# Moving two of the eight input low-part splits of the first projection from the vector engine to GpSimd

A Trainium2 kernel in raw Bass, reviewed for correctness before it was run.

## The reference

~~~python
import numpy as np
import jax
import jax.numpy as jnp
def _softmax(x, axis=-1):
    return jax.nn.softmax(x, axis=axis)
def _gelu(x):
    return jax.nn.gelu(x, approximate=True)
def _silu(x):
    return jax.nn.silu(x)
def _sigmoid(x):
    return jax.nn.sigmoid(x)
def _layernorm(x, axis=-1, eps=1e-05):
    m = jnp.mean(x, axis=axis, keepdims=True)
    v = jnp.var(x, axis=axis, keepdims=True)
    return (x - m) / jnp.sqrt(v + eps)
def _scatter_add(tgt, idx, src, axis=0):
    return tgt.at[idx].add(src)
def _segment_sum(src, seg, n):
    return jax.ops.segment_sum(src, seg, n)
kernel_name = 'mk_seq_postln_d2_jaxref_r4_d4237e'
def setup_inputs(seed: int=0):
    np.random.seed(seed)
    _w = jnp.asarray
    def _L0_attn_setup():
        import jax, jax.numpy as jnp
        import numpy as np
        import math
        B, N, D, H, G = (4, 512, 256, 16, 512)
        HD = D // H
        MAX_SEQ = 512
        STRIDE = (G - 1) / max(MAX_SEQ - 1, 1)
        def _forward(x, Wqkvg, bqkvg, wave_frequency, wave_damping, wave_phase, field_coupling, Wout, bout):
            b, n, d = x.shape
            qkvg = x @ Wqkvg.T + bqkvg
            q, k, v, gate_raw = jnp.split(qkvg, 4, axis=-1)
            to_heads = lambda t: t.reshape(b, n, H, HD).transpose(0, 2, 1, 3)
            q, k, v = (to_heads(q), to_heads(k), to_heads(v))
            seq_pos = jnp.arange(n, dtype=jnp.float32)
            field_pos = jnp.clip(seq_pos * STRIDE, 0.0, G - 2)
            idx_lo = jnp.clip(field_pos.astype(jnp.int32), 0, G - 2)
            idx_hi = idx_lo + 1
            frac = jnp.clip(field_pos - idx_lo.astype(jnp.float32), 0.0, 1.0)
            w_lo = (1.0 - frac)[None, None, :, None]
            w_hi = frac[None, None, :, None]
            q_feat = jax.nn.elu(q) + 1.0
            k_feat = jax.nn.elu(k) + 1.0
            deposit = k_feat * v
            field = jnp.zeros((b, H, G, HD), deposit.dtype)
            field = field.at[:, :, idx_lo, :].add(deposit * w_lo)
            field = field.at[:, :, idx_hi, :].add(deposit * w_hi)
            t = jnp.arange(G, dtype=jnp.float32)
            alpha = jax.nn.softplus(wave_damping)[:, None]
            omega = wave_frequency[:, None]
            phi = wave_phase[:, None]
            kernels = jnp.exp(-alpha * t[None, :]) * jnp.cos(omega * t[None, :] + phi)
            kernels = kernels / jnp.clip(jnp.sum(jnp.abs(kernels), axis=1, keepdims=True), 1e-08)
            kernel_fft = jnp.fft.rfft(kernels, n=2 * G, axis=-1)
            field_fft = jnp.fft.rfft(field, n=2 * G, axis=2)
            convolved = jnp.fft.irfft(field_fft * kernel_fft[None, :, :, None], n=2 * G, axis=2)[:, :, :G, :]
            coupling = jax.nn.softmax(field_coupling, axis=-1)
            field_c = jnp.einsum('ij,bjgd->bigd', coupling, convolved)
            gathered = field_c[:, :, idx_lo, :] * w_lo + field_c[:, :, idx_hi, :] * w_hi
            wave_output = q_feat * gathered
            gate = jax.nn.sigmoid(gate_raw).reshape(b, n, H, HD).transpose(0, 2, 1, 3)
            output = (wave_output * gate).transpose(0, 2, 1, 3).reshape(b, n, d)
            return output @ Wout.T + bout
        key = jax.random.key(seed)
        ks = jax.random.split(key, 5)
        x = jax.random.normal(ks[0], (B, N, D), jnp.float32)
        Wqkvg = jax.random.normal(ks[1], (4 * D, D), jnp.float32) * 0.02
        Wqkvg = Wqkvg.at[3 * D:].set(0.0)
        bqkvg = jnp.concatenate([jnp.zeros(3 * D, jnp.float32), jnp.full((D,), 2.0, jnp.float32)])
        wave_frequency = jnp.linspace(0.3, 4.0, H, dtype=jnp.float32)
        wave_damping = jnp.linspace(-3.0, 0.5, H, dtype=jnp.float32)
        wave_phase = jnp.linspace(0.0, math.pi, H, dtype=jnp.float32)
        field_coupling = jnp.eye(H, dtype=jnp.float32) + jax.random.normal(ks[2], (H, H), jnp.float32) * 0.01
        Wout = jax.random.normal(ks[3], (D, D), jnp.float32) * 0.02
        bout = jnp.zeros(D, jnp.float32)
        return dict(x=x, Wqkvg=Wqkvg, bqkvg=bqkvg, wave_frequency=wave_frequency, wave_damping=wave_damping, wave_phase=wave_phase, field_coupling=field_coupling, Wout=Wout, bout=bout)
    _L0_attn_in = _L0_attn_setup()
    def _L0_ffn_setup():
        import jax, jax.numpy as jnp
        import numpy as np
        BLOCK = 16
        _GRID = jnp.array([0.0, 0.5, 1.0, 1.5, 2.0, 3.0, 4.0, 6.0], dtype=jnp.float32)
        _MID = jnp.array([0.25, 0.75, 1.25, 1.75, 2.5, 3.5, 5.0], dtype=jnp.float32)
        def fp4_quant_dequant(x):
            shape = x.shape
            xb = x.reshape(shape[:-1] + (shape[-1] // BLOCK, BLOCK))
            scale = jnp.max(jnp.abs(xb), axis=-1, keepdims=True) / 6.0
            scale = jnp.maximum(scale, jnp.float32(1e-12))
            xn = xb / scale
            idx = jnp.searchsorted(_MID, jnp.abs(xn))
            q = _GRID[idx] * jnp.sign(xn) * scale
            return q.reshape(shape)
        def fp4_linear(x, w):
            xq = fp4_quant_dequant(x)
            wq = fp4_quant_dequant(w)
            return jnp.einsum('bsk,nk->bsn', xq, wq)
        key = jax.random.key(seed)
        k1, k2, k3, k4 = jax.random.split(key, 4)
        H, I = (256, 704)
        x = jax.random.normal(k1, (4, 1024, H), dtype=jnp.float32)
        w_gate = jax.random.normal(k2, (I, H), dtype=jnp.float32) * 0.02
        w_up = jax.random.normal(k3, (I, H), dtype=jnp.float32) * 0.02
        w_down = jax.random.normal(k4, (H, I), dtype=jnp.float32) * 0.02
        return {'x': x, 'w_gate': w_gate, 'w_up': w_up, 'w_down': w_down}
    _L0_ffn_in = _L0_ffn_setup()
    def _L1_attn_setup():
        import jax, jax.numpy as jnp
        import numpy as np
        B, N, DIM_IN, DIM_INNER, DIM_OUT, WINDOW = (4, 1024, 256, 256, 256, 128)
        key = jax.random.key(seed)
        k1, k2, k3, k4 = jax.random.split(key, 4)
        x = jax.random.normal(k1, (B, N, DIM_IN), dtype=jnp.float32)
        w_qkv = jax.random.normal(k2, (DIM_IN, 3 * DIM_INNER), dtype=jnp.float32) / np.sqrt(DIM_IN)
        w_out = jax.random.normal(k3, (DIM_INNER, DIM_OUT), dtype=jnp.float32) / np.sqrt(DIM_INNER)
        b_out = jax.random.normal(k4, (DIM_OUT,), dtype=jnp.float32) * 0.01
        return {'x': x, 'w_qkv': w_qkv, 'w_out': w_out, 'b_out': b_out}
    _L1_attn_in = _L1_attn_setup()
    def _L1_ffn_setup():
        import jax, jax.numpy as jnp
        import numpy as np
        TOP_K = 2
        EPS = 1e-20
        key = jax.random.key(seed)
        ks = jax.random.split(key, 8)
        B, S, H, E, D = (4, 512, 256, 8, 512)
        s = 0.02
        return {'x': jax.random.normal(ks[0], (B, S, H), dtype=jnp.float32), 'Wr': jax.random.normal(ks[1], (H, E), dtype=jnp.float32) * s, 'Wg': jax.random.normal(ks[2], (E, H, D), dtype=jnp.float32) * s, 'Wu': jax.random.normal(ks[3], (E, H, D), dtype=jnp.float32) * s, 'Wd': jax.random.normal(ks[4], (E, D, H), dtype=jnp.float32) * s, 'Sg': jax.random.normal(ks[5], (H, D), dtype=jnp.float32) * s, 'Su': jax.random.normal(ks[6], (H, D), dtype=jnp.float32) * s, 'Sd': jax.random.normal(ks[7], (D, H), dtype=jnp.float32) * s}
    _L1_ffn_in = _L1_ffn_setup()
    _d = {'L0_attn_x': _L0_attn_in['x'], 'L0_attn_Wqkvg': _L0_attn_in['Wqkvg'], 'L0_attn_bqkvg': _L0_attn_in['bqkvg'], 'L0_attn_wave_frequency': _L0_attn_in['wave_frequency'], 'L0_attn_wave_damping': _L0_attn_in['wave_damping'], 'L0_attn_wave_phase': _L0_attn_in['wave_phase'], 'L0_attn_field_coupling': _L0_attn_in['field_coupling'], 'L0_attn_Wout': _L0_attn_in['Wout'], 'L0_attn_bout': _L0_attn_in['bout'], 'L0_ffn_w_gate': _L0_ffn_in['w_gate'], 'L0_ffn_w_up': _L0_ffn_in['w_up'], 'L0_ffn_w_down': _L0_ffn_in['w_down'], 'L1_attn_w_qkv': _L1_attn_in['w_qkv'], 'L1_attn_w_out': _L1_attn_in['w_out'], 'L1_attn_b_out': _L1_attn_in['b_out'], 'L1_ffn_Wr': _L1_ffn_in['Wr'], 'L1_ffn_Wg': _L1_ffn_in['Wg'], 'L1_ffn_Wu': _L1_ffn_in['Wu'], 'L1_ffn_Wd': _L1_ffn_in['Wd'], 'L1_ffn_Sg': _L1_ffn_in['Sg'], 'L1_ffn_Su': _L1_ffn_in['Su'], 'L1_ffn_Sd': _L1_ffn_in['Sd']}
    _x0 = _d['L0_attn_x']
    _d['L0_attn_x'] = jax.random.normal(jax.random.fold_in(jax.random.key(seed), 1), (4, 1024, 256), dtype=_x0.dtype)
    del _x0
    return _d
def reference(L0_attn_x, L0_attn_Wqkvg, L0_attn_bqkvg, L0_attn_wave_frequency, L0_attn_wave_damping, L0_attn_wave_phase, L0_attn_field_coupling, L0_attn_Wout, L0_attn_bout, L0_ffn_w_gate, L0_ffn_w_up, L0_ffn_w_down, L1_attn_w_qkv, L1_attn_w_out, L1_attn_b_out, L1_ffn_Wr, L1_ffn_Wg, L1_ffn_Wu, L1_ffn_Wd, L1_ffn_Sg, L1_ffn_Su, L1_ffn_Sd):
    def _L0_attn_ref(x, Wqkvg, bqkvg, wave_frequency, wave_damping, wave_phase, field_coupling, Wout, bout):
        import jax, jax.numpy as jnp
        import numpy as np
        import math
        B, N, D, H, G = (4, 512, 256, 16, 512)
        HD = D // H
        MAX_SEQ = 512
        STRIDE = (G - 1) / max(MAX_SEQ - 1, 1)
        def _forward(x, Wqkvg, bqkvg, wave_frequency, wave_damping, wave_phase, field_coupling, Wout, bout):
            b, n, d = x.shape
            qkvg = x @ Wqkvg.T + bqkvg
            q, k, v, gate_raw = jnp.split(qkvg, 4, axis=-1)
            to_heads = lambda t: t.reshape(b, n, H, HD).transpose(0, 2, 1, 3)
            q, k, v = (to_heads(q), to_heads(k), to_heads(v))
            seq_pos = jnp.arange(n, dtype=jnp.float32)
            field_pos = jnp.clip(seq_pos * STRIDE, 0.0, G - 2)
            idx_lo = jnp.clip(field_pos.astype(jnp.int32), 0, G - 2)
            idx_hi = idx_lo + 1
            frac = jnp.clip(field_pos - idx_lo.astype(jnp.float32), 0.0, 1.0)
            w_lo = (1.0 - frac)[None, None, :, None]
            w_hi = frac[None, None, :, None]
            q_feat = jax.nn.elu(q) + 1.0
            k_feat = jax.nn.elu(k) + 1.0
            deposit = k_feat * v
            field = jnp.zeros((b, H, G, HD), deposit.dtype)
            field = field.at[:, :, idx_lo, :].add(deposit * w_lo)
            field = field.at[:, :, idx_hi, :].add(deposit * w_hi)
            t = jnp.arange(G, dtype=jnp.float32)
            alpha = jax.nn.softplus(wave_damping)[:, None]
            omega = wave_frequency[:, None]
            phi = wave_phase[:, None]
            kernels = jnp.exp(-alpha * t[None, :]) * jnp.cos(omega * t[None, :] + phi)
            kernels = kernels / jnp.clip(jnp.sum(jnp.abs(kernels), axis=1, keepdims=True), 1e-08)
            kernel_fft = jnp.fft.rfft(kernels, n=2 * G, axis=-1)
            field_fft = jnp.fft.rfft(field, n=2 * G, axis=2)
            convolved = jnp.fft.irfft(field_fft * kernel_fft[None, :, :, None], n=2 * G, axis=2)[:, :, :G, :]
            coupling = jax.nn.softmax(field_coupling, axis=-1)
            field_c = jnp.einsum('ij,bjgd->bigd', coupling, convolved)
            gathered = field_c[:, :, idx_lo, :] * w_lo + field_c[:, :, idx_hi, :] * w_hi
            wave_output = q_feat * gathered
            gate = jax.nn.sigmoid(gate_raw).reshape(b, n, H, HD).transpose(0, 2, 1, 3)
            output = (wave_output * gate).transpose(0, 2, 1, 3).reshape(b, n, d)
            return output @ Wout.T + bout
        return _forward(x, Wqkvg, bqkvg, wave_frequency, wave_damping, wave_phase, field_coupling, Wout, bout)
    def _L0_ffn_ref(x, w_gate, w_up, w_down):
        import jax, jax.numpy as jnp
        import numpy as np
        BLOCK = 16
        _GRID = jnp.array([0.0, 0.5, 1.0, 1.5, 2.0, 3.0, 4.0, 6.0], dtype=jnp.float32)
        _MID = jnp.array([0.25, 0.75, 1.25, 1.75, 2.5, 3.5, 5.0], dtype=jnp.float32)
        def fp4_quant_dequant(x):
            shape = x.shape
            xb = x.reshape(shape[:-1] + (shape[-1] // BLOCK, BLOCK))
            scale = jnp.max(jnp.abs(xb), axis=-1, keepdims=True) / 6.0
            scale = jnp.maximum(scale, jnp.float32(1e-12))
            xn = xb / scale
            idx = jnp.searchsorted(_MID, jnp.abs(xn))
            q = _GRID[idx] * jnp.sign(xn) * scale
            return q.reshape(shape)
        def fp4_linear(x, w):
            xq = fp4_quant_dequant(x)
            wq = fp4_quant_dequant(w)
            return jnp.einsum('bsk,nk->bsn', xq, wq)
        gate = fp4_linear(x, w_gate)
        y = fp4_linear(x, w_up)
        h = jax.nn.silu(gate) * y
        return fp4_linear(h, w_down)
    def _L1_attn_ref(x, w_qkv, w_out, b_out):
        import jax, jax.numpy as jnp
        import numpy as np
        B, N, DIM_IN, DIM_INNER, DIM_OUT, WINDOW = (4, 1024, 256, 256, 256, 128)
        b, n, _ = x.shape
        w = WINDOW
        scale = DIM_INNER ** (-0.5)
        qkv = jnp.einsum('bnd,de->bne', x, w_qkv)
        q, k, v = jnp.split(qkv, 3, axis=-1)
        nw = n // w
        win = lambda t: t.reshape(b, nw, w, DIM_INNER)
        q, k, v = (win(q), win(k), win(v))
        kp = jnp.pad(k, ((0, 0), (1, 0), (0, 0), (0, 0)))
        k2 = jnp.concatenate([kp[:, :-1], kp[:, 1:]], axis=2)
        v2 = k2
        sim = jnp.einsum('bwid,bwjd->bwij', q, k2) * scale
        i, j = (w, 2 * w)
        mask = jnp.triu(jnp.ones((i, j), dtype=bool), j - i + 1)
        mask_value = -jnp.finfo(sim.dtype).max
        sim = jnp.where(mask[None, None], mask_value, sim)
        attn = jax.nn.softmax(sim, axis=-1)
        out = jnp.einsum('bwij,bwjd->bwid', attn, v2)
        out = out.reshape(b, n, DIM_INNER)[:, :n]
        return jnp.einsum('bnd,de->bne', out, w_out) + b_out
    def _L1_ffn_ref(x, Wr, Wg, Wu, Wd, Sg, Su, Sd):
        import jax, jax.numpy as jnp
        import numpy as np
        TOP_K = 2
        EPS = 1e-20
        B, S, H = x.shape
        T = B * S
        xt = x.reshape(T, H)
        scores = jax.nn.softmax(xt @ Wr, axis=-1)
        topk_w, topk_idx = jax.lax.top_k(scores, TOP_K)
        topk_w = topk_w / (topk_w.sum(axis=-1, keepdims=True) + EPS)
        g = jax.nn.silu(jnp.einsum('th,ehd->etd', xt, Wg))
        u = jnp.einsum('th,ehd->etd', xt, Wu)
        out_all = jnp.einsum('etd,edh->eth', g * u, Wd)
        tok = jnp.arange(T)[:, None]
        gathered = out_all[topk_idx, tok, :]
        out = jnp.sum(gathered * topk_w[..., None], axis=1).reshape(B, S, H)
        shared = jax.nn.silu(x @ Sg) * (x @ Su) @ Sd
        return out + shared
    x = L0_attn_x
    x = _layernorm(x + _L0_attn_ref(x, L0_attn_Wqkvg, L0_attn_bqkvg, L0_attn_wave_frequency, L0_attn_wave_damping, L0_attn_wave_phase, L0_attn_field_coupling, L0_attn_Wout, L0_attn_bout), axis=-1)
    x = _layernorm(x + _L0_ffn_ref(x, L0_ffn_w_gate, L0_ffn_w_up, L0_ffn_w_down), axis=-1)
    x = _layernorm(x + _L1_attn_ref(x, L1_attn_w_qkv, L1_attn_w_out, L1_attn_b_out), axis=-1)
    x = _layernorm(x + _L1_ffn_ref(x, L1_ffn_Wr, L1_ffn_Wg, L1_ffn_Wu, L1_ffn_Wd, L1_ffn_Sg, L1_ffn_Su, L1_ffn_Sd), axis=-1)
    return x
_drawn_inputs = setup_inputs
def setup_inputs(seed=0):
    import zlib
    import numpy as np
    out = dict(_drawn_inputs(seed))
    spreads = {'L0_attn_bout': (0.0, 0.1)}
    factors = {'L1_attn_b_out': 6.247,
     'L1_ffn_Wr': 3.867,
     'L1_ffn_Wg': 3.368,
     'L1_ffn_Wu': 3.339,
     'L1_ffn_Wd': 3.336,
     'L1_ffn_Sg': 3.046,
     'L1_ffn_Su': 3.006,
     'L1_ffn_Sd': 3.026}
    for name, (base, spread) in spreads.items():
        noise = np.random.default_rng([zlib.crc32(name.encode()), seed]).standard_normal(out[name].shape)
        drawn = base * np.exp(spread * noise) if base else spread * noise
        out[name] = jnp.asarray(drawn.astype(out[name].dtype))
    for name, factor in factors.items():
        out[name] = (out[name] * factor).astype(out[name].dtype)
    return out
~~~

## The kernel before

This version passed the check below.

Parts that the change does not touch are left out, as marked.

~~~python
import concourse.bass as bass
from concourse import mybir
from contextlib import ExitStack
F32 = mybir.dt.float32
F32R = mybir.dt.float32r
BF16, F16 = mybir.dt.bfloat16, mybir.dt.float16
U32, U16 = mybir.dt.uint32, mybir.dt.uint16
ALU = mybir.AluOpType
ACT = mybir.ActivationFunctionType
AX = mybir.AxisListType
P = 128
B, N, D = 4, 1024, 256
T = B * N
NT = T // P
TB = N // P
KD = D // P
NCH = T // 512
CH = 512
HEADS, G = 16, 512
HD = D // HEADS
LAST = G - 2
EPS = 1e-5
SCALE = D ** -0.5
TWO_PI = 6.2831850
ROUND = 12582912.0
C_ID, C_IOTA, C_CAUSAL, C_CHAN = 0, 128, 640, 896
C_HALF = 912
C_EPS = 920
C_TRI, C_ONE, C_DOWN = 928, 1056, 1184
C_TOKEN = 1192
C_END = 1224
FF = 704
FFP = 768
FT = FFP // P
E = 8
EH = 512
EW = 2 * KD * EH + EH // P * D
SLOT = 2 * EW
NE = 2 * NT + E - 1
TOKEN_0 = T // 2
DIRECT = 6
GROUPS = ((DIRECT, 8),) + tuple((i, min(i + 4, NE)) for i in range(8, NE, 4))
STAGES = 6
PARTS = 2 * (2 * KD * EH + EH // P * D) // (2 * D)
SLOTS = 3
AHEAD = 2
RX = 6
ORDER = ((0, 1, 6, 7, 4, 5, 2, 3), (4, 5, 2, 3, 0, 1, 6, 7))
COLUMN = (0, 1, 6, 7, 2, 3, 4, 5)
FEATURE = ((1, 5, 3), (3, 5, 1))
NP = NT // 2
EARLY_AT = 76 * 1024
TOP = 133 * 1024
BLK = 16
BELOW_ONE = 1 - 2.0 ** -24
MAGIC = 1.0625 * 2.0 ** 22
XB, HB = 2 * D // BLK, 2 * FF // BLK
def wait(eng, sem, n):
    if not isinstance(n, int) or n > 0:
        eng.wait_ge(sem, n)
def order(c):
    return (0, 1, 4, 5, 2, 3, 6, 7) if c == 2 else ORDER[c % 2]
# ... lines 63 to 68 left out
def build(nc, cst, xT, x, wqkvgT, wave_cols, bias_cols, coupling_rows, woutT, bout, wgu_rows, wd_rows, wqk_T, wo_rows, bo, wr, experts, out):
    ctx = ExitStack()
    with ctx:
# ... lines 72 to 80 left out
        def sem(name):
            return ctx.enter_context(nc.semaphore(name))
        arena = ctx.enter_context(nc.sbuf_tensor("arena", [P, 206 * 1024 // 4], F32))
        base = nc.sbuf_base - 206 * 1024
        PS = ctx.enter_context(nc.psum_tensor("PS", [P, 8, 512], F32))
        X = sb("X", [P, NT, D])
        C = sb("C", [P, C_END])
# ... lines 88 to 93 left out
        XS = nc.dram_tensor("tokens_by_expert", [NE * P, D], F32).ap()
        XD = nc.dram_tensor("tokens", [T, D], F32).ap()
        XTD = nc.dram_tensor("tokens_transposed", [NCH, P, KD, CH], F32).ap()
        YS = nc.dram_tensor("expert_outputs", [NE * P, D], F32).ap()
        ld_b2 = sem("ld_b2")
        WQh, WQl = sb("WQh", [P, KD, 4 * D], F32R), sb("WQl", [P, KD, 4 * D], F32R)
        xraw = sb("xraw", [P, 2, KD, CH])
        xh, xl = sb("xh", [P, 2, KD, CH], F32R), sb("xl", [P, 2, KD, CH], F32R)
        eq, rq, eg, ek, rk = (sb(n, [P, 2, CH]) for n in ("eq", "rq", "eg", "ek", "rk"))
        qf, kf = sb("qf", [P, 2, CH]), sb("kf", [P, 2, CH])
        features_end = place["at"]
        MC = sb("MC", [P, KD, D])
        we = [sb("we_0", [P, 2 * FFP])]
        QG = sb("QG", [P, KD, 2, N])
        DEP = sb("DEP", [P, KD, CH])
        dsum = sb("dsum", [P, KD, 2])
        cosA, sinA, cosB, sinB = (sb(n, [P, KD, CH]) for n in ("cosA", "sinA", "cosB", "sinB"))
        F1, F2, S1, S2 = (sb(n, [P, KD, CH]) for n in ("F1", "F2", "S1", "S2"))
        Y = sb("Y", [P, KD, CH])
        y_end = place["at"]
# ... lines 114 to 139 left out
        WD = sb("WD", [P, FT, D])
# ... lines 141 to 159 left out
        (ld_b, q_scaled, q_sized, q_grid, wq_b, wt, wt_hi, wt_lo, xq_n, xq_m, xq_a, xq_b, xt, xt_hi, xt_lo, gu, hs_done, hq_b, ht, ht_hi,
         down, b_sum, b_mv, b_rs, b_ln, up_) = (sem("b_" + n) for n in (
            "ld", "q_scaled", "q_sized", "q_grid", "wq_b", "wt", "wt_hi", "wt_lo", "xq_n", "xq_m", "xq_a", "xq_b", "xt", "xt_hi", "xt_lo",
            "gu", "hs_done", "hq_b", "ht", "ht_hi", "down", "sum", "mv", "rs", "ln", "up"))
# ... lines 164 to 180 left out
        (c_ld, c_whi, c_wlo, c_wp, c_xt, c_xhi, c_xlo, c_y, c_yhi, c_ylo, c_z, c_zhi, c_zlo, c_sim, c_max,
         c_exp, c_pt, c_phi, c_plo, c_pv, c_res, c_bias, c_mv, c_rs, c_ln) = (sem("c_" + n) for n in (
            "ld", "whi", "wlo", "wp", "xt", "xhi", "xlo", "y", "yhi", "ylo", "z", "zhi", "zlo", "sim", "max",
            "exp", "pt", "phi", "plo", "pv", "res", "bias", "mv", "rs", "ln"))
# ... lines 185 to 228 left out
        tile_of, row_of = sb("tile_of", [P, NT, 2, 2], F16), sb("row_of", [P, NT, 2, 2], F16)
        bigt = sb("bigt", [P, NE + 1, E])
        past, third = sb("past", [P, NE + 1]), sb("third", [P, NE + 1])
        columns = sb("columns", [P, P], F16)
        sco, oh1 = sb("sco", [P, NT, E]), sb("oh1", [P, NT, E])
        tokens = sb("tokens", [P, NT, 4], F16)
        assert place["at"] <= slot_at + 8 * SLOT
        place["at"] = slot_at
        gathered = [sb(f"gathered{c}", [P, 2, 4, D]) for c in range(NCH)]
        mv4 = sb("mv4", [P, NCH, 4, 2])
        rstd4, nmr4 = sb("rstd4", [P, NCH, 4]), sb("nmr4", [P, NCH, 4])
        pause = sb("pause", [P, NT, 2, 28])
        d_rt, d_rx = sem("d_rt"), sem("d_rx")
        (d_ld, d_xhi, d_xlo, d_lg, d_max, d_exp, d_oh, d_pre, d_raw, d_shi, d_slo, d_gu, d_si,
         d_hb, d_hhi, d_hlo, d_dn, d_add, d_xe0, d_xe1, e_t, e_xhi, e_xlo, e_gu, e_si, e_hb, e_ht, e_hhi, e_hlo, e_dn, e_y,
         e_st0, e_st1, w_ready, d_mv, d_rs, d_ln) = (sem("d_" + n) for n in (
            "ld", "xhi", "xlo", "lg", "max", "exp", "oh", "pre", "raw", "shi", "slo", "gu", "si",
            "hb", "hhi", "hlo", "dn", "add", "xe0", "xe1", "et", "exhi", "exlo", "egu", "esi", "ehb", "eht", "ehhi", "ehlo",
            "edn", "ey", "est0", "est1", "wready", "mv", "rs", "ln"))
        d_gr = [sem("d_gathered" + str(i)) for i in range(NCH)]
        d_gr_last, d_mv_last, d_rs_last, d_ln_last = (sem("d_" + n + "_last") for n in ("gr", "mv", "rs", "ln"))
        x_kept, d_tile, d_row, d_table, d_token_of, d_stage0, d_stage1, d_rows, d_row0, d_row1, d_last = (
            sem("d_" + n) for n in ("x_kept", "tile", "row", "table", "token_of", "stage0", "stage1", "rows", "row0", "row1", "last"))
        d_stage = (d_stage0, d_stage1)
        stages = [even_rows[:, i] for i in range(2)]
        stages += [t[:, 2 * i:2 * i + 2].rearrange("p a (b d) -> p (a b) d", d=D).bitcast(F32) for t in (Hh, Hl) for i in range(2)]
        d_xe, e_st = (d_xe0, d_xe1), (e_st0, e_st1)
        d_raw2 = sem("d_raw_on")
        xt_kept, d_lx, p_dev, high_part = (sem("d_" + n) for n in ("xt_kept", "lx", "p_dev", "high_part"))
        (ld_c, ld_wq, ld_wc, ld_x, ld_wo, ld_cp, ld_x0, ld_x1, s_out) = (
            sem(n) for n in ("ld_c", "ld_wq", "ld_wc", "ld_x", "ld_wo", "ld_cp", "ld_x0", "ld_x1", "s_out"))
        ld_xc = (ld_x0, ld_x1)
        (wq_hi, wq_lo, x_hi, x_lo, proj, act_q, dve_a, dve_v, act_s, dve_s, turns_done, pe_s) = (
            sem(n) for n in ("wq_hi", "wq_lo", "x_hi", "x_lo", "proj", "act_q", "dve_a", "dve_v",
                             "act_s", "dve_s", "turns_done", "pe_s"))
        (mix_set, kernel_set, mix_scaled, y_sum, coup, wave0, w_tail, oproj, ob_rows, ln_sum, ln_done) = (
            sem(n) for n in ("mix_set", "kernel_set", "mix_scaled", "y_sum", "coup", "wave0", "w_tail",
                             "oproj", "ob_rows", "ln_sum", "ln_done"))
        mv_done, rs_done, act_g, act_k = sem("mv_done"), sem("rs_done"), sem("act_g"), sem("act_k")
        weights = []
        for g in range(6):
            hi, lo = ((WGh[:, g], WGl[:, g]) if g < 4 else
                      (WD[:, 3 * (g - 4):3 * (g - 3)].rearrange("p a c -> p (a c)"), None))
            bank = 6 if g < 4 else 5
            weights.append((hi, lo, PS[:, bank:bank + 2].rearrange("p a c -> p (a c)")[:, 0:FFP]))
        BANK = (6, 4) + (6, 0) * ((NCH - 2) // 2)
        def down_parts(c, j):
            return 2 * AHEAD + 5 * (c - AHEAD) + (j + 1 if j < 3 else 5)
        TABLES = ((cosA, sinA, F2), (cosB, sinB, S2))
        block = ctx.enter_context(nc.Block())
        @block.sync
        def _(sp):
            sp.dma_start(wraw[:], wqkvgT).then_inc(ld_wq, 16)
            for h in range(2):
                sp.dma_start(xraw[:, h], xT[:, :, h * CH:(h + 1) * CH]).then_inc(ld_xc[h], 16)
            sp.dma_start(woraw[:], woutT).then_inc(ld_wo, 16)
            sp.dma_start(ob[:], bout.partition_broadcast(2)).then_inc(ld_wo, 16)
            sp.wait_ge(x_hi, 1)
            sp.wait_ge(x_lo, 1)
            sp.dma_start(xraw[:, 0], xT[:, :, 2 * CH:3 * CH]).then_inc(ld_xc[0], 16)
            sp.dma_start(X[:], x).then_inc(ld_x, 16)
            sp.wait_ge(x_hi, 2)
            sp.wait_ge(x_lo, 2)
            sp.dma_start(xraw[:, 1], xT[:, :, 3 * CH:4 * CH]).then_inc(ld_xc[1], 16)
            sp.dma_start(we[0][:], wgu_rows[:, 0]).then_inc(ld_b, 16)
            sp.dma_start(we[1][:], wgu_rows[:, 1]).then_inc(ld_b, 16)
            with sp.Fori(2, B) as b:
                for h in range(2):
                    sp.wait_ge(x_hi, 2 * b + h - 1)
                    sp.wait_ge(x_lo, 2 * b + h - 1)
                    sp.dma_start(xraw[:, h], xT[:, :, bass.ds((2 * b + h) * CH, CH)]).then_inc(ld_xc[h], 16)
            sp.wait_ge(proj, 8 * 2 * B)
            sp.dma_start(wrow[:], wd_rows).then_inc(ld_b2, 16)
            sp.wait_ge(ln_done, B)
            sp.dma_start(cw[:, 0:2], wqk_T).then_inc(c_ld, 16)
            sp.dma_start(cw[:, 2], wo_rows).then_inc(c_ld, 16)
            sp.dma_start(ob2[:], bo.partition_broadcast(P)).then_inc(c_ld, 16)
# ... lines 306 to 312 left out
            def transposed_kept(c):
                sp.wait_ge(d_rx, c + 1)
                sp.dma_start(XTD[c], rx[:, c % RX]).then_inc(xt_kept, 16)
            with sp.Fori(0, NCH - 1) as c:
                rows_kept(c)
            sp.wait_ge(d_lg, 1)
# ... lines 319 to 325 left out
            def store(i, h):
                sp.wait_ge(e_y, i + 1)
                sp.dma_start(YS[bass.ds(i * P, P)], ye[:, h]).then_inc(e_st[h], 16)
            with sp.Fori(0, NE // 2) as r:
                for h in range(2):
                    store(2 * r + h, h)
# ... lines 332 to 341 left out
        def _(act):
# ... lines 343 to 349 left out
            def split_x(b, h):
                act.wait_ge(ld_xc[h], 16 * (b + 1))
                wait(act, proj, 8 * (2 * b + h - 1))
                act.activation(xh[:, h], xraw[:, h], ACT.Copy).then_inc(x_hi, 1)
            split_x(0, 0)
            split_x(0, 1)
# ... lines 356 to 378 left out
            def next_high(b, h):
                if b < B - 1:
                    act.wait_ge(ld_xc[h], 16 * (b + 2))
                    act.wait_ge(proj, 8 * (2 * b + h + 1))
                    act.activation(xh[:, h], xraw[:, h], ACT.Copy).then_inc(x_hi, 1)
            def features(b, h):
                for j in order(2 * b + h):
# ... lines 386 to 521 left out
            attention_normalise(3)
            with act.Fori(2, NP // 2 - 1) as r:
                step(2 * r, 0)
                step(2 * r + 1, 1)
# ... lines 526 to 612 left out
            act.activation(hi_of[2], raw_of[2][:], ACT.Copy).then_inc(d_shi, 1)
            with act.Fori(1, B - 1) as b:
                for h in range(2):
                    step_chunk(2 * b + h, h)
# ... lines 617 to 684 left out
            for i in range(1, 5):
                tile(i, i % 2, groups=1 if i == 3 else None)
            with act.Fori(0, NE // 4 - 2) as g:
                for i in range(5, 9):
                    tile(4 * g + i, i % 2, groups=g + 2 if i == 5 else None)
            act.wait_ge(d_rows, 16 * len(GROUPS))
            load_rows(AHEAD)
            for i in range(4 * (NE // 4) - 3, NE):
                tile(i, i % 2, final=i == NE - 1)
                if i == NE - 3:
                    x_high_late(AHEAD)
            h_high_e(NE - 1, 0)
            for c in range(AHEAD, NCH - 1):
                shared(c)
            shared(7, chunks=((), (), ((0, 0, 4),), ((1, 0, 4),)))
            for c in range(2, NCH - 1):
                normalise(c, 0, 4)
            normalise(NCH - 1, 0, 2)
            act.wait_ge(d_rs_last, 1)
            at = 4 * (NCH - 1) + 2
            act.activation(X[:, at], X[:, at], ACT.Identity, scale=rstd4[:, NCH - 1, 2:3], bias=nmr4[:, NCH - 1, 2:3]).then_inc(d_ln_last, 1)
        @block.gpsimd
        def _(pool):
            pool.memset(zrow[:], 0.0)
            pool.wait_ge(ld_c, 16)
            pool.wait_ge(dve_s, 2)
            pool.tensor_tensor(cpe[:], cpe[:], cs[:, 2].unsqueeze(2).to_broadcast([P, KD, HEADS]), ALU.mult)
            pool.drain()
            for m in range(KD):
                pool.tensor_tensor(QG[:, m, 1, CH:CH + D].rearrange("p (j d) -> p j d", d=HD),
                                   cpe[:, m].unsqueeze(2).to_broadcast([P, HEADS, HD]),
                                   C[:, C_CHAN:C_CHAN + HD].unsqueeze(1).to_broadcast([P, HEADS, HD]),
                                   ALU.mult).then_inc(mix_set, 1)
            def inverse_deviation(b):
                pool.wait_ge(mv_done, b + 1)
                wait(pool, ln_done, b)
                pool.tensor_tensor(rstd[:], mv[:, :, 1], C[:, C_EPS:C_EPS + TB], ALU.add)
                pool.tensor_tensor(nmr[:], zrow[:, 0:TB], mv[:, :, 0], ALU.subtract)
                pool.drain()
                pool.tensor_tensor(rstd[:], rstd[:], C[:, C_HALF:C_HALF + TB], ALU.pow)
                pool.drain()
                pool.tensor_tensor(nmr[:], nmr[:], rstd[:], ALU.mult).then_inc(rs_done, 1)
            with pool.Fori(1, B - 1) as b:
                inverse_deviation(b - 1)
            def dequantise(dst, x_, s_, n, done):
                pool.tensor_tensor(dst.rearrange("p (b e) -> p b e", e=BLK), x_.rearrange("p (b e) -> p b e", e=BLK),
                                   s_.unsqueeze(2).to_broadcast([P, n // BLK, BLK]), ALU.mult).then_inc(done, 1)
            def x_grid(u, par):
                pool.wait_ge(xq_a, u + 1)
                wait(pool, xt, u)
                dequantise(bq[:], bx[:, par], qsc[:, par, 0:XB], 2 * D, xq_b)
            x_grid(0, 0)
            pool.wait_ge(y_sum, B + 2)
            pool.memset(hq[:, :, :, FF:], 0.0)
            def h_grid(v, par):
                pool.wait_ge(q_grid, v + 4)
                wait(pool, ht, 2 * v - 2)
                for i in range(2):
                    half = slice(i * FF, (i + 1) * FF)
                    dequantise(hq[:, par, i, 0:FF], hx[:, par, half],
                               qsc[:, 1 - par, XB + i * FF // BLK:XB + (i + 1) * FF // BLK], FF, hq_b)
            def deviation(v, par):
                pool.wait_ge(b_mv, v + 1)
                wait(pool, b_ln, v - 1)
                pool.tensor_tensor(brs[:, par], bmv[:, par, :, 1], C[:, C_EPS:C_EPS + 2], ALU.add)
                pool.tensor_tensor(bnm[:, par], zrow[:, 0:2], bmv[:, par, :, 0], ALU.subtract)
                pool.drain()
                pool.tensor_tensor(brs[:, par], brs[:, par], C[:, C_HALF:C_HALF + 2], ALU.pow)
                pool.drain()
                pool.tensor_tensor(bnm[:, par], bnm[:, par], brs[:, par], ALU.mult).then_inc(b_rs, 1)
            def step(u, par):
                if live(u, -1, NP - 2):
                    x_grid(u + 2, par)
                if live(u, 3, NP + 3):
                    deviation(u - 3, 1 - par)
                if live(u, 1, NP + 1):
                    h_grid(u - 1, 1 - par)
            step(-1, 1)
            step(0, 0)
            pool.wait_ge(q_grid, 3)
            dequantise(wrow[:], wq1[:], wsc[:], 2 * FFP, wq_b)
            inverse_deviation(B - 2)
            step(1, 1)
            step(2, 0)
            inverse_deviation(B - 1)
            step(3, 1)
            with pool.Fori(2, NP // 2 - 1) as r:
                step(2 * r, 0)
                step(2 * r + 1, 1)
# ... lines 774 to 776 left out
            def add_bias(c, h):
                pool.wait_ge(c_xt, c + 1)
                rows = X[:, bass.ds(4 * c, 4)]
                pool.tensor_tensor(rows, rows, ob2[:, :].unsqueeze(1).to_broadcast([P, 4, D]), ALU.add).then_inc(c_bias, 1)
            def deviation2(c, h):
                pool.wait_ge(c_mv, c + 1)
# ... lines 783 to 802 left out
            step_chunk(1, 1)
            with pool.Fori(1, B - 1) as b:
                for h in range(2):
                    step_chunk(2 * b + h, h)
            for c in range(NCH - 2, NCH + 1):
                step_chunk(c, c % 2)
            def split_expert(e):
                n = (e + 2) % SLOTS
                hi, lo, raw = (t.rearrange("p (n d) -> p n d", d=D) for t in (hi_of[n], lo_of[n], raw_of[n][:]))
                pool.tensor_tensor(hi, raw, zrow[:, :].unsqueeze(1).to_broadcast([P, EW // D, D]), ALU.add)
                pool.drain()
                pool.tensor_tensor(lo, raw, hi.bitcast(F32), ALU.subtract).then_inc(w_ready, 1)
            def split_part(e, n):
                place_, half, cols = (e + 2) % SLOTS, n % 2, slice(n // 2 * 2 * D, (n // 2 + 1) * 2 * D)
                hi, lo, raw = (t[:, cols].rearrange("p (n d) -> p n d", d=D) for t in (hi_of[place_], lo_of[place_], raw_of[place_]))
                if half == 0:
                    pool.tensor_tensor(hi, raw, zrow[:, :].unsqueeze(1).to_broadcast([P, 2, D]), ALU.add).then_inc(high_part, 1)
                else:
                    pool.wait_ge(high_part, PARTS // 2 * (e - 2) + n // 2 + 1)
# ... lines 822 to 884 left out
            def deviation4(n, first, end, strips=slice(0, 4), done=d_rs):
                chunks, width = slice(first, end), strips.stop - strips.start
                eps, half = (C[:, at:at + width].unsqueeze(1).to_broadcast([P, end - first, width]) for at in (C_EPS, C_HALF))
                zeros = zrow[:, 0:width].unsqueeze(1).to_broadcast([P, end - first, width])
                pool.tensor_tensor(rstd4[:, chunks, strips], mv4[:, chunks, strips, 1], eps, ALU.add)
                pool.tensor_tensor(nmr4[:, chunks, strips], zeros, mv4[:, chunks, strips, 0], ALU.subtract).then_inc(p_dev, 1)
# ... lines 891 to 910 left out
        def _(dve):
            def split_low(b, h):
                dve.wait_ge(x_hi, 2 * b + h + 1)
                dve.tensor_tensor(xl[:, h], xraw[:, h], xh[:, h].bitcast(F32), ALU.subtract).then_inc(x_lo, 1)
            def weight_low(k):
                dve.wait_ge(wq_hi, k + 1)
# ... lines 917 to 925 left out
            dve.tensor_scalar(sm[:, 13], sm[:, 7], ROUND, ROUND, ALU.add, ALU.subtract)
            split_low(0, 0)
            dve.wait_ge(ld_cp, 16)
            dve.tensor_reduce(cs[:, 0], cpl[:], AX.X, ALU.max, negate=True).then_inc(dve_s, 1)
# ... lines 930 to 954 left out
            dve.drain()
            dve.tensor_scalar(F2[:], Wv[:, 0, :, 0:CH], ROUND, None, ALU.add)
            for m in range(KD):
                dve.tensor_scalar(S1[:, m], Wv[:, 0, m, 0:CH], sm[:, 17, m:m + 1], None, ALU.add)
            dve.tensor_tensor(sm[:, 9], sm[:, 9], sm[:, 10], ALU.add)
            dve.tensor_tensor(sm[:, 10], sm[:, 10], sm[:, 1], ALU.mult)
            dve.drain()
            dve.scalar_tensor_tensor(F2[:], F2[:], ROUND, Wv[:, 0, :, 0:CH], ALU.subtract, ALU.subtract)
            dve.tensor_scalar(S2[:], S1[:], ROUND, None, ALU.add)
            dve.reciprocal(sm[:, 9], sm[:, 9])
            dve.tensor_tensor(sm[:, 22], sm[:, 22], sm[:, 10], ALU.add)
            dve.drain()
            dve.scalar_tensor_tensor(S2[:], S2[:], ROUND, S1[:], ALU.subtract, ALU.subtract)
            dve.tensor_tensor(sm[:, 19], sm[:, 19], sm[:, 9], ALU.mult)
            split_low(0, 1)
            dve.drain()
            for cos_, _, turns in TABLES:
# ... lines 972 to 989 left out
            def values(c):
                for m in range(KD):
                    dve.wait_ge(proj, 8 * c + order(c).index(6 + m) + 1)
                    if c % 2 == 0:
                        dve.scalar_tensor_tensor(DEP[:, m], PS[:, 6 + m], bc[:, 4 + m:5 + m], kf[:, m],
                                                 ALU.add, ALU.mult).then_inc(dve_v, 1)
                    else:
                        dve.scalar_tensor_tensor(kf[:, m], PS[:, 6 + m], bc[:, 4 + m:5 + m], kf[:, m],
                                                 ALU.add, ALU.mult, accum_out=dsum[:, m, 0:1]).then_inc(dve_v, 1)
            def half(b, par, h):
                c = 2 * b + h
                if h == 0:
                    queries(c)
                    keys(c)
                else:
                    keys(c)
                    queries(c)
                gated(c, par)
                values(c)
                dve.drain()
            half(0, 0, 0)
            split_low(1, 0)
            def mix_scale():
                dve.wait_ge(act_s, 17)
                dve.tensor_scalar(sm[:, 12], sm[:, 12], 1e-8, None, ALU.max)
                dve.drain()
                dve.reciprocal(sm[:, 12], sm[:, 12])
                dve.drain()
                for k in range(KD):
                    dve.tensor_scalar(MC[:, k], MC[:, k], sm[:, 12, k:k + 1], 0.5, ALU.mult, ALU.mult).then_inc(mix_scaled, 1)
            def recurrences(tables=0):
                dve.tensor_tensor(F1[:], DEP[:], cosA[:], ALU.mult)
                dve.tensor_tensor(F2[:], DEP[:], sinA[:], ALU.mult)
                dve.drain()
                for m in range(KD):
                    dve.tensor_tensor_scan(S1[:, m], sm[:, 18, m:m + 1].to_broadcast([P, CH]), F1[:, m], 0.0, ALU.mult, ALU.add)
                wait(dve, act_s, tables)
                for m in range(KD):
                    dve.tensor_tensor_scan(S2[:, m], sm[:, 18, m:m + 1].to_broadcast([P, CH]), F2[:, m], 0.0, ALU.mult, ALU.add)
            def rotate():
                dve.drain()
                dve.tensor_tensor(F1[:], S1[:], cosB[:], ALU.mult)
                dve.tensor_tensor(F2[:], S2[:], sinB[:], ALU.mult)
                dve.drain()
                dve.tensor_tensor(Y[:], F1[:], F2[:], ALU.add).then_inc(y_sum, 1)
            def conv(b):
                dve.drain()
                dve.tensor_tensor(dsum[:, :, 0:1], dsum[:, :, 0:1], DEP[:, :, G - 1:G], ALU.add)
                dve.drain()
                dve.tensor_tensor(DEP[:, :, LAST:LAST + 1], DEP[:, :, LAST:LAST + 1], dsum[:, :, 0:1], ALU.add)
                dve.drain()
                recurrences()
                residual(b - 1)
                rotate()
            def conv_last_column():
                last, before, spare = (slice(i, i + 1) for i in (LAST, LAST - 1, LAST + 1))
                dve.drain()
                dve.tensor_tensor(dsum[:, :, 0:1], dsum[:, :, 0:1], DEP[:, :, G - 1:G], ALU.add)
                for S in (S1, S2):
                    dve.tensor_tensor(S[:, :, spare], S[:, :, before], sm[:, 18].unsqueeze(2), ALU.mult)
                dve.drain()
                dve.tensor_tensor(DEP[:, :, last], DEP[:, :, last], dsum[:, :, 0:1], ALU.add)
                dve.drain()
                dve.tensor_tensor(F1[:, :, last], DEP[:, :, last], cosA[:, :, last], ALU.mult)
                dve.tensor_tensor(F2[:, :, last], DEP[:, :, last], sinA[:, :, last], ALU.mult)
                dve.drain()
                for S, F in ((S1, F1), (S2, F2)):
                    dve.tensor_tensor(S[:, :, last], S[:, :, spare], F[:, :, last], ALU.add)
                dve.drain()
                dve.tensor_tensor(F1[:, :, last], S1[:, :, last], cosB[:, :, last], ALU.mult)
                dve.tensor_tensor(F2[:, :, last], S2[:, :, last], sinB[:, :, last], ALU.mult)
                dve.drain()
                dve.tensor_tensor(Y[:, :, last], F1[:, :, last], F2[:, :, last], ALU.add).then_inc(y_sum, 1)
            def wave_ahead(b, par):
                for m in range(KD):
                    dve.wait_ge(coup, coupled(b) + m + 1)
                    dve.tensor_tensor(Wv[:, par, m, 0:LAST], PS[:, m, 0:LAST], QG[:, m, par, 0:LAST], ALU.mult).then_inc(wave0, 1)
# ... lines 1067 to 1091 left out
            def over_scale(x_, src, inv, done):
                dve.scalar_tensor_tensor(blocks(x_), blocks(src), BELOW_ONE, inv.unsqueeze(2).to_broadcast([P, inv.shape[1], BLK]),
                                         ALU.mult, ALU.mult).then_inc(done, 1)
            def to_grid(x_, m_, done):
# ... lines 1096 to 1120 left out
                scales(wes[:, g], wei[:])
                over_scale(we[g][:], we[g][:], wei[:], q_scaled)
            def early_dequantised(g):
                dve.drain()
                dve.tensor_tensor(blocks(we[g][:]), blocks(we[g][:]), wes[:, g].unsqueeze(2).to_broadcast([P, 2 * FFP // BLK, BLK]),
                                  ALU.mult).then_inc(wq_b, 1)
            def weights_low(g):
                dve.wait_ge(wt_hi, g + 1)
                dve.tensor_tensor(weights[g][1], weights[g][2], weights[g][0].bitcast(F32), ALU.subtract).then_inc(wt_lo, 1)
            dve.wait_ge(act_s, 9)
            recurrences(tables=2 * KD + 7)
            keys(1)
            dve.drain()
            values(1)
            for m in range(KD):
                dve.wait_ge(act_s, 14 + m)
                dve.tensor_tensor(Wv[:, 0, m, 0:CH], Wv[:, 0, m, 0:CH], cosB[:, m], ALU.mult).then_inc(kernel_set, 1)
            rotate()
            queries(1)
            gated(1, 0)
            mix_scale()
            conv_last_column()
            split_low(1, 1)
            dve.wait_ge(ld_wo, 32)
            dve.tensor_copy(onr[:], C[0:2, C_ONE:C_ONE + P])
            dve.tensor_copy(obr[:, 1], ob[:])
            dve.drain()
            dve.tensor_tensor(obr[:, 0], ob[:], obr[:, 1].bitcast(F32), ALU.subtract)
            dve.drain()
            dve.tensor_copy(obr[0:1, 0], ob[0:1, :]).then_inc(ob_rows, 1)
            half(1, 1, 0)
            wave_ahead(0, 0)
            split_low(2, 0)
            early_largest(0)
            wave_last_column(0)
            early_scaled(0)
            half(1, 1, 1)
            conv(1)
            split_low(2, 1)
            dve.wait_ge(q_sized, 1)
            to_grid(we[0][:], wm[:], q_grid)
            early_dequantised(0)
            half(2, 0, 0)
            split_low(3, 0)
            wave(1, 1)
            early_largest(1)
            early_scaled(1)
            half(2, 0, 1)
            conv(2)
            split_low(3, 1)
            half(3, 1, 0)
            wave(2, 0)
            recurrences()
            rotate()
            half(3, 1, 1)
            conv_last_column()
            wave_ahead(3, 1)
            residual(2, 0, 2)
            dve.wait_ge(q_sized, 2)
            to_grid(we[1][:], wm[:], q_grid)
            weights_low(0)
            residual(2, 2, 4)
            wave_last_column(3)
            dve.wait_ge(ln_done, 1)
            x_largest(0, 0)
            scales(qsc[:, 0, 0:XB], qinv[:, 0:XB])
            x_scaled(0, 0)
            early_dequantised(1)
            weights_low(1)
            x_to_grid(0, 0)
            weights_low(2)
            residual(3)
            weights_low(3)
            def x_low(u, par):
                dve.wait_ge(xt_hi, u + 1)
                dve.tensor_tensor(bxl[:, par].rearrange("p t k c -> p (t k c)"), PS[:, 4],
                                  bxh[:, par].rearrange("p t k c -> p (t k c)").bitcast(F32), ALU.subtract).then_inc(xt_lo, 1)
            def residual(v):
                wait(dve, b_rs, v - 1)
                dve.wait_ge(down, 2 * v + 2)
                rows = X[:, bass.ds(2 * v, 2)]
                dve.tensor_tensor(rows, PS[:, 7].rearrange("p (t d) -> p t d", d=D), rows, ALU.add).then_inc(b_sum, 1)
            def statistics(v, par):
                dve.drain()
                for i in range(2):
                    dve.bn_stats(st6[:, i], X[:, 2 * v + i])
                dve.drain()
                for i in range(2):
# ... lines 1209 to 1260 left out
            dve.wait_ge(ln_done, B)
            with dve.Fori(3, NP // 2 - 1) as r:
                step(2 * r, 0)
                step(2 * r + 1, 1)
# ... lines 1265 to 1296 left out
            def masked(c):
                for w in range(2):
# ... lines 1299 to 1301 left out
                    dve.tensor_tensor(sc[:, 2 * w:2 * w + 2], PS[:, 4 + w].rearrange("p (a c) -> p a c", a=2),
                                      C[:, C_CAUSAL:C_CAUSAL + 2 * P].unsqueeze(1).to_broadcast([P, 2, 2 * P]), ALU.add)
                    dve.drain()
                    dve.tensor_reduce(sneg[:, 2 * w:2 * w + 2], sc[:, 2 * w:2 * w + 2], AX.X, ALU.max, negate=True).then_inc(c_max, 1)
# ... lines 1306 to 1345 left out
            for c in range(2):
                step(c, c % 2)
            with dve.Fori(1, B - 1) as b:
                for h in range(2):
                    step(2 * b + h, h)
# ... lines 1351 to 1358 left out
            def each(v):
                return v.unsqueeze(2).to_broadcast([P, NT, E])
            def every(v):
                return v.unsqueeze(1).to_broadcast([P, NT, E])
            def pairs(v, n):
                return v.rearrange("p (n d) -> p n d", d=2).unsqueeze(1).to_broadcast([P, n, v.shape[1] // 2, 2])
            def doubled(v, n):
                return v.rearrange("p t j d -> p (t j) d").unsqueeze(2).to_broadcast([P, v.shape[1] * 2, n, 2])
            def twice(v):
                return v.rearrange("p t j -> p (t j)").unsqueeze(2).to_broadcast([P, 2 * NT, 2])
            dve.tensor_copy(columns[:], C[:, C_IOTA:C_IOTA + P])
            dve.tensor_copy(tokens[:], C[:, C_TOKEN:C_TOKEN + NT].unsqueeze(2).to_broadcast([P, NT, 4]))
            dve.tensor_copy(tri[:], C[:, C_TRI:C_TRI + P])
            dve.tensor_copy(ones[:], C[:, C_ONE:C_ONE + P])
# ... lines 1373 to 1443 left out
            dve.tensor_copy(cum_tiles[:], r8[2][:])
            dve.tensor_tensor(bigt[:], r8[2][:].unsqueeze(1).to_broadcast([P, NE + 1, E]),
                              C[:, C_IOTA:C_IOTA + NE + 1].unsqueeze(2).to_broadcast([P, NE + 1, E]), ALU.is_le)
            hidden(1, 0)
            dve.drain()
# ... lines 1449 to 1562 left out
            tile(2, 0)
            with dve.Fori(1, (NE - 5) // 2) as r:
                tile(2 * r + 1, 1)
                tile(2 * r + 2, 0)
# ... lines 1567 to 1593 left out
        def _(pe):
# ... lines 1595 to 1598 left out
            def project(b, h, blocks=slice(0, 8)):
                c = 2 * b + h
                pe.wait_ge(x_hi, c + 1)
                for j in order(c)[blocks]:
                    o = COLUMN[j]
# ... lines 1604 to 1615 left out
                    for k in range(KD):
                        pe.matmul(PS[:, j], WQh[:, k, cols], xh[:, h, k], start=k == 0, stop=False)
                    for k in range(KD):
                        if j == order(0)[0] and c == 0:
                            pe.wait_ge(wq_lo, k + 1)
                        pe.matmul(PS[:, j], WQl[:, k, cols], xh[:, h, k], start=False, stop=False)
                    if j == order(c)[0]:
                        pe.wait_ge(x_lo, c + 1)
                    for k in range(KD):
                        mm = pe.matmul(PS[:, j], WQh[:, k, cols], xl[:, h, k], start=False, stop=k == KD - 1)
                    mm.then_inc(proj, 1)
            def couple(b, c, first=0, end=CH):
# ... lines 1628 to 1633 left out
            def out_bias(c):
# ... lines 1635 to 1637 left out
                for i in range(TB // 2):
                    pe.matmul(PS[:, 2 + i].rearrange("p (t d) -> p t d", d=D), onr[:], obr[:, 0].unsqueeze(1).to_broadcast([2, 2, D]),
                              start=True, stop=False)
            def out_project(b, first=0, end=TB):
# ... lines 1642 to 1758 left out
            step(3, 1)
            with pe.Fori(2, NP // 2 - 1) as r:
                step(2 * r, 0)
                step(2 * r + 1, 1)
# ... lines 1763 to 2004 left out
            tile(4, 0, at)
            with pe.Fori(2, (NE - 5) // 2) as r:
                at = tile(2 * r + 1, 1)
                tile(2 * r + 2, 0, at)
# ... lines 2009 to 2024 left out
OUT_SHAPE = (P, NT, D)
def constants():
    import numpy as np
    c = np.zeros((P, C_END), np.float32)
    c[:, C_ID:C_ID + P] = np.eye(P)
# ... lines 2030 to 2040 left out
def layout(**a):
    import numpy as np
    def by_channel(w):
        return np.ascontiguousarray(w.reshape(-1, P, w.shape[-1]).transpose(1, 0, 2))
# ... lines 2045 to 2074 left out
def kernel(**inputs):
    import numpy as np
    import concourse.bacc as bacc
    from concourse.bass_utils import run_bass_kernel_spmd
    nc = bacc.Bacc("TRN2", target_bir_lowering=False, num_devices=1)
    arrays = {name: np.ascontiguousarray(a) for name, a in layout(**inputs).items()}
    args = [nc.dram_tensor(name, a.shape, mybir.dt.from_np(a.dtype), kind="ExternalInput").ap() for name, a in arrays.items()]
    y = nc.dram_tensor("y", OUT_SHAPE, F32, kind="ExternalOutput").ap()
# ... lines 2083 to 2086 left out
~~~

## The change

The projection multiplies each input chunk as a float32r high part plus a float32r low part, and the vector engine has been computing every low part. The change gives the low parts of chunks 5 and 7 to GpSimd, which is almost idle in this phase, to shorten the vector engine's path. A new semaphore, `scanned`, counts the first S2 scan of each recurrence, so that GpSimd starts its split at a chosen point in the convolution of batches 1 and 2. The GpSimd loop over `inverse_deviation` is unrolled so that each split comes before one deviation.

~~~diff
--- before.py
+++ after.py
@@ -263,8 +263,9 @@
                              "act_s", "dve_s", "turns_done", "pe_s"))
         (mix_set, kernel_set, mix_scaled, y_sum, coup, wave0, w_tail, oproj, ob_rows, ln_sum, ln_done) = (
             sem(n) for n in ("mix_set", "kernel_set", "mix_scaled", "y_sum", "coup", "wave0", "w_tail",
                              "oproj", "ob_rows", "ln_sum", "ln_done"))
+        scanned = sem("scanned")
         mv_done, rs_done, act_g, act_k = sem("mv_done"), sem("rs_done"), sem("act_g"), sem("act_k")
         weights = []
         for g in range(6):
             hi, lo = ((WGh[:, g], WGl[:, g]) if g < 4 else
@@ -723,10 +724,17 @@
                 pool.drain()
                 pool.tensor_tensor(rstd[:], rstd[:], C[:, C_HALF:C_HALF + TB], ALU.pow)
                 pool.drain()
                 pool.tensor_tensor(nmr[:], nmr[:], rstd[:], ALU.mult).then_inc(rs_done, 1)
-            with pool.Fori(1, B - 1) as b:
-                inverse_deviation(b - 1)
+            def split_low(c):
+                pool.wait_ge(x_hi, c + 1)
+                pool.tensor_tensor(xl[:, c % 2], xraw[:, c % 2], xh[:, c % 2].bitcast(F32), ALU.subtract).then_inc(x_lo, 1)
+            pool.wait_ge(scanned, 2)
+            split_low(5)
+            inverse_deviation(0)
+            pool.wait_ge(scanned, 3)
+            split_low(7)
+            inverse_deviation(1)
             def dequantise(dst, x_, s_, n, done):
                 pool.tensor_tensor(dst.rearrange("p (b e) -> p b e", e=BLK), x_.rearrange("p (b e) -> p b e", e=BLK),
                                    s_.unsqueeze(2).to_broadcast([P, n // BLK, BLK]), ALU.mult).then_inc(done, 1)
             def x_grid(u, par):
@@ -1024,9 +1032,11 @@
                 for m in range(KD):
                     dve.tensor_tensor_scan(S1[:, m], sm[:, 18, m:m + 1].to_broadcast([P, CH]), F1[:, m], 0.0, ALU.mult, ALU.add)
                 wait(dve, act_s, tables)
                 for m in range(KD):
-                    dve.tensor_tensor_scan(S2[:, m], sm[:, 18, m:m + 1].to_broadcast([P, CH]), F2[:, m], 0.0, ALU.mult, ALU.add)
+                    scan = dve.tensor_tensor_scan(S2[:, m], sm[:, 18, m:m + 1].to_broadcast([P, CH]), F2[:, m], 0.0, ALU.mult, ALU.add)
+                    if m == 0:
+                        scan.then_inc(scanned, 1)
             def rotate():
                 dve.drain()
                 dve.tensor_tensor(F1[:], S1[:], cosB[:], ALU.mult)
                 dve.tensor_tensor(F2[:], S2[:], sinB[:], ALU.mult)
@@ -1155,9 +1165,8 @@
             wave_last_column(0)
             early_scaled(0)
             half(1, 1, 1)
             conv(1)
-            split_low(2, 1)
             dve.wait_ge(q_sized, 1)
             to_grid(we[0][:], wm[:], q_grid)
             early_dequantised(0)
             half(2, 0, 0)
@@ -1166,9 +1175,8 @@
             early_largest(1)
             early_scaled(1)
             half(2, 0, 1)
             conv(2)
-            split_low(3, 1)
             half(3, 1, 0)
             wave(2, 0)
             recurrences()
             rotate()
~~~

## The check

The check is the build for the chip, then a run in the instruction-level simulator with its race detector on. The run must end, and the outputs must be finite and agree with the reference within bounds. The ways it can end:

A. it passes
B. a data race: two accesses to the same memory (SBUF, PSUM or DRAM) that nothing orders, a PSUM bank conflict among them
C. a semaphore race: a wait that different increments can meet, or an increment or clear that is not ordered with a wait and can change what the wait sees
D. deadlock or hang: instructions wait on each other for ever, whether the build finds the cycle, the simulator stops, or the run times out
E. NaN or inf turns up in an output or on the way
F. wrong values: finite, but they differ from the reference by more than the check allows
G. a read of memory that was never written or still holds another tile's data, or an access out of bounds
H. the build refuses the kernel: no space, an operand or instruction that the hardware rules do not allow, or a check of the builder such as low-precision accumulation
I. the chip stops the program with an error

## The review, before the run

**Counts.** `x_lo` still gets eight increments. DVE gives chunks 0, 1, 2, 3, 4 and 6, and Pool gives 5 and 7. `scanned` rises once per `recurrences` call: 1 in the opening call, 2 in `conv(1)`, 3 in `conv(2)`, 4 for batch 3. Pool's waits for 2 and 3 therefore name `conv(1)` and `conv(2)`. The unrolled `inverse_deviation(0)` and `(1)` equal the two trips of the old `Fori(1, B - 1)`.

**Data into Pool's split.** `pool.wait_ge(x_hi, c + 1)` is the guard DVE used.
- For chunk 5, `x_hi` 6 comes from `next_high(1, 1)`. That waited for `ld_xc[1]` at 48, so `xraw[:, 1]` has landed. It also waited for `proj` at 32, so PE has finished reading chunk 3 from `xl[:, 1]`.
- For chunk 7 the values are 64 and 48. Both are safe.

**Shapes and dtypes.** The operands are `[P, KD, CH]` in SBUF with a float32r output, the form Pool already uses in `split_expert`. No PSUM operand appears. The arithmetic is the same subtraction. One more semaphore is taken from the 256 on the core, of which some are reserved.

**Progress.**
- Pool blocks on `x_hi` 6 before producing `rs_done` 1, and on `x_hi` 8 before `rs_done` 2. This would deadlock only if ACT normalised batch 0 before `next_high(1, 1)`, or batch 1 before `next_high(2, 1)`.
- The residuals feeding those normalisations come after `half(1, 1, 1)` and `half(2, 0, 1)`, so the usual order is safe. The ACT sequence is not shown.
- PE's chunk 5 waits for Pool. Pool waits for `conv(1)`, which needs only chunk 3. There is no cycle.

**Later reuse of `xraw` and `xl`.** Pool's chunk 7 split feeds `project(3, 1)`. Users that wait for `proj` 64, such as SP before loading `wrow`, or that follow `half(3, 1, 1)` on DVE, are ordered after it.

**Order of the `x_lo` increments.** This deserves the least trust. Every consumer treats the count as a chunk number: PE uses `pe.wait_ge(x_lo, c + 1)`, and SP uses `sp.wait_ge(x_lo, 2 * b + h - 1)`. That is sound only if chunk c's increment always precedes chunk c+1's. With DVE alone, program order gave this. Now:
- 4 before 5: DVE's `split_low(2, 0)` precedes `conv(1)`, and Pool waits for `scanned` 2. Ordered.
- 6 before 7: `split_low(3, 0)` precedes `conv(2)`, and Pool waits for `scanned` 3. Ordered.
- 5 before 6: DVE's `split_low(3, 0)` waits only for `x_hi` 7.
  - ACT gives that after `ld_xc[0]` reaches 64 and `proj` reaches 40, which is the end of chunk 4.
  - SP issues chunk 6's load after `x_hi` 5 and `x_lo` 5.
  - `half(2, 0, 0)` consumes chunk 4. None of these shown waits needs Pool's chunk 5.

So after the five increments for chunks 0 to 4, the sixth may come from Pool (chunk 5) or DVE (chunk 6). PE's wait for 6 before multiplying `xl[:, 1]` can be met by the wrong one. So can SP's wait for 6 before it overwrites `xraw[:, 1]` with chunk 7 while Pool may still read it. Waits for 7 and 8 are sound.

In time Pool almost surely wins, since DVE still has a scan, `residual(0)`, `rotate`, the weight grid and a whole half to do. The values would then be right, but a detector that works on ordering need not accept this.

One chain could close the gap. Pool's `rs_done` 1 follows split 5 and two drains. If ACT normalises batch 0 before `next_high(2, 0)`, then `x_hi` 7 follows split 5. The code shown does not establish that order, and `next_high(2, 0)` needs only chunk 4, so it may well stand earlier. A separate semaphore for Pool's splits would remove the question.

Chances: A 0.34, B 0.07, C 0.48, D 0.06, E 0.01, F 0.01, G 0.01, H 0.01, I 0.01.

Forecast: C

## The result

The version failed with a semaphore race.

~~~text
SemaphoreRace: DVE (I-2976) increments semaphore 231:x_lo from 6 to 7 and is not ordered after SP (I-9757)'s wait for it >= 6, which can be met by Pool (I-1760) (incremented it to 6) and also by this update: on hardware the wait may pass after either.
~~~

## The repair

A later version passed the same check. Against the failing version:

~~~diff
--- before.py
+++ after.py
@@ -1164,18 +1164,19 @@
             early_largest(0)
             wave_last_column(0)
             early_scaled(0)
             half(1, 1, 1)
             conv(1)
             dve.wait_ge(q_sized, 1)
             to_grid(we[0][:], wm[:], q_grid)
             early_dequantised(0)
             half(2, 0, 0)
+            dve.wait_ge(x_lo, 6)
             split_low(3, 0)
             wave(1, 1)
             early_largest(1)
             early_scaled(1)
             half(2, 0, 1)
             conv(2)
             half(3, 1, 0)
             wave(2, 0)
             recurrences()
~~~

## Why

**The fault.** `x_lo` counts finished low parts, and its readers use the count as a chunk number. SP waits with `sp.wait_ge(x_lo, 2 * b + h - 1)` before it reloads a half of `xraw`. PE waits with `pe.wait_ge(x_lo, c + 1)` before it multiplies `xl`. That works only if the increments come in chunk order.

Before the change, DVE made all eight increments in program order. After it, DVE makes those for chunks 0, 1, 2, 3, 4 and 6, and Pool makes those for 5 and 7. Nothing orders Pool's chunk 5 before DVE's chunk 6:

- Pool's `split_low(5)` waits for `scanned` 2, the first S2 scan inside `conv(1)`, and for `x_hi` 6.
- DVE's `split_low(3, 0)`, chunk 6, comes later in DVE's program and waits only for `x_hi` 7.
- ACT raises `x_hi` to 7 in `next_high(2, 0)`, after `ld_xc[0]` reaches 64 and `proj` reaches 40, the end of chunk 4. Neither value needs Pool's split.

`scanned` therefore orders Pool after a point in DVE's stream, but nothing orders DVE's chunk 6 after Pool's chunk 5.

**The message.** After chunks 0 to 4 the count is 5. In the simulated order Pool's `split_low(5)` raised it to 6, and the seventh increment, DVE's for chunk 6, raised it to 7. In the SP code printed, the wait for 6 is the trip b = 3, h = 1 of `sp.Fori(2, B)`: 2·3 + 1 − 1 = 6. It guards the load of chunk 7 into `xraw[:, 1]`, which Pool reads for chunk 5. Had DVE come first, its increment would have made the 6. That is the wait "which can be met by Pool" and "also by this update". PE's wait for 6 before chunk 5's low product has the same gap, although the message names only SP's.

The other pairs are ordered. Chunk 4 precedes chunk 5 because `split_low(2, 0)` stands before `conv(1)` and Pool waits for `scanned` 2. Chunk 6 precedes chunk 7 because `split_low(3, 0)` stands before `conv(2)` and Pool waits for `scanned` 3.

**The repair.** Its one added line is `dve.wait_ge(x_lo, 6)`, ahead of `split_low(3, 0)`. At that point DVE has made five increments. Pool cannot yet have made its second, because `scanned` 3 comes later in DVE's program. So 6 can only mean that chunk 5's low part is written.

DVE's next increment then always goes from 6 to 7, and no wait for 6 can pass without Pool's split. This cures the ambiguity for SP and PE alike; it does not merely quiet the check. The later version passed with it.

The wait adds no cycle: Pool's split needs `conv(1)`, already behind DVE, and `x_hi` 6, whose shown guards `ld_xc[1]` 48 and `proj` 32 concern chunk 5's load and chunk 3's products. It has to stand after `conv(1)`'s first S2 scan; ahead of that, DVE would wait for Pool while Pool waited for `scanned` 2. The other lines in the hunk are context.

The evidence does not show that DVE ever arrived first in a run. The message gives the order Pool, then DVE. A separate semaphore for Pool's splits, with SP's and PE's waits changed to match, should also remove the ambiguity; that was not run.

## On a chip

It could do harm: if DVE's chunk 6 came first, SP could load chunk 7 over `xraw[:, 1]` while Pool still needs chunk 5 there, and PE could multiply a stale `xl[:, 1]`, giving wrong sums. This rests on the code, on the message's "on hardware the wait may pass after either", and on the Trainium skill's architecture overview, by which engines run in parallel and synchronise only through semaphores. The program order makes Pool likely to win, so the harm may be rare; no chip run is shown.

## The review in hindsight

The review was right, in both letter and cause. The deciding step was to read `x_lo` as a chunk number and then test each neighbouring pair of increments for an order: 4 before 5, 5 before 6, 6 before 7. For 5 before 6 it followed DVE's only guard, `x_hi` 7, back to `ld_xc[0]` 64 and `proj` 40, and found nothing of Pool's in it. It also named the very SP wait in the message, for 6 before chunk 7 overwrites `xraw[:, 1]`.

It kept timing apart from ordering: "Pool almost surely wins" did not become a reason to pass. The possible rescue through `rs_done` 1 was left open because the ACT order is not shown, and the result shows that no such chain closed the gap.

## What to carry to other kernels

When part of a job moves to a second engine, list every semaphore that both engines now increment and every wait that reads its count as an index. For each neighbouring pair of increments, find the wait that orders one before the other; between two engines program order no longer does it, and an order in one direction, such as `scanned` here, does not give the reverse. A total that adds up and a comfortable margin in time are not an order. A wait on the shared count just before the later increment can restore it, if no other increment can meet that wait and it stands after whatever the other engine needs.
